# Stage order of the fused MLP phase, placement of the top-k search items in its slots, and the scratch output of the scalar engine's counting pass

A Trainium2 kernel in raw Bass, reviewed for correctness before it was run.

## The reference

~~~python
import numpy as np
import jax
import jax.numpy as jnp
def _softmax(x, axis=-1):
    return jax.nn.softmax(x, axis=axis)
def _gelu(x):
    return jax.nn.gelu(x, approximate=True)
def _silu(x):
    return jax.nn.silu(x)
def _sigmoid(x):
    return jax.nn.sigmoid(x)
def _layernorm(x, axis=-1, eps=1e-05):
    m = jnp.mean(x, axis=axis, keepdims=True)
    v = jnp.var(x, axis=axis, keepdims=True)
    return (x - m) / jnp.sqrt(v + eps)
def _scatter_add(tgt, idx, src, axis=0):
    return tgt.at[idx].add(src)
def _segment_sum(src, seg, n):
    return jax.ops.segment_sum(src, seg, n)
kernel_name = 'mk_hybrid_d1_jaxref_r8_9882a5'
def setup_inputs(seed: int=0):
    np.random.seed(seed)
    _w = jnp.asarray
    def _L0_attn_a_setup():
        import jax, jax.numpy as jnp
        import numpy as np
        import math
        B, L, D, H = (32, 64, 512, 32)
        HD = D // H
        key = jax.random.key(seed)
        ks = jax.random.split(key, 9)
        s = 1.0 / math.sqrt(D)
        return {'x': jax.random.normal(ks[0], (B, L, D), jnp.float32), 'Wq': jax.random.normal(ks[1], (D, D), jnp.float32) * s, 'bq': jax.random.normal(ks[2], (D,), jnp.float32) * s, 'Wk': jax.random.normal(ks[3], (D, D), jnp.float32) * s, 'bk': jax.random.normal(ks[4], (D,), jnp.float32) * s, 'Wv': jax.random.normal(ks[5], (D, D), jnp.float32) * s, 'bv': jax.random.normal(ks[6], (D,), jnp.float32) * s, 'Wo': jax.random.normal(ks[7], (D, D), jnp.float32) * s, 'bo': jax.random.normal(ks[8], (D,), jnp.float32) * s}
    _L0_attn_a_in = _L0_attn_a_setup()
    def _L0_attn_b_setup():
        import jax, jax.numpy as jnp
        import numpy as np
        K_FACTOR = 0.5
        key = jax.random.key(seed)
        k1, k2, k3, k4 = jax.random.split(key, 4)
        B, S, H, I = (1, 256, 512, 1376)
        x = jax.random.normal(k1, (B, S, H), dtype=jnp.float32)
        w_gate = jax.random.normal(k2, (I, H), dtype=jnp.float32) * 0.02
        w_up = jax.random.normal(k3, (I, H), dtype=jnp.float32) * 0.02
        w_down = jax.random.normal(k4, (H, I), dtype=jnp.float32) * 0.02
        return {'x': x, 'w_gate': w_gate, 'w_up': w_up, 'w_down': w_down}
    _L0_attn_b_in = _L0_attn_b_setup()
    def _L0_ffn_setup():
        import jax, jax.numpy as jnp
        import numpy as np
        GROUP_SIZE = 128
        def dequantize(imatrix, scales, zeros, group_size, out_dtype):
            rs = jnp.repeat(scales, group_size, axis=0)
            rz = jnp.repeat(zeros, group_size, axis=0)
            return ((imatrix.astype(rs.dtype) - rz.astype(rs.dtype)) * rs).astype(out_dtype)
        key = jax.random.key(seed)
        ks = jax.random.split(key, 10)
        H, I, G = (512, 1792, GROUP_SIZE)
        B, S = (4, 256)
        x = jax.random.normal(ks[0], (B, S, H), dtype=jnp.float32)
        gate_w = jax.random.randint(ks[1], (H, I), 0, 16, dtype=jnp.int32)
        gate_z = jax.random.randint(ks[2], (H // G, I), 0, 16, dtype=jnp.int32)
        gate_s = jax.random.uniform(ks[3], (H // G, I), dtype=jnp.float32) * 0.01
        up_w = jax.random.randint(ks[4], (H, I), 0, 16, dtype=jnp.int32)
        up_z = jax.random.randint(ks[5], (H // G, I), 0, 16, dtype=jnp.int32)
        up_s = jax.random.uniform(ks[6], (H // G, I), dtype=jnp.float32) * 0.01
        down_w = jax.random.randint(ks[7], (I, H), 0, 16, dtype=jnp.int32)
        down_z = jax.random.randint(ks[8], (I // G, H), 0, 16, dtype=jnp.int32)
        down_s = jax.random.uniform(ks[9], (I // G, H), dtype=jnp.float32) * 0.01
        return {'x': x, 'gate_w': gate_w, 'gate_z': gate_z, 'gate_s': gate_s, 'up_w': up_w, 'up_z': up_z, 'up_s': up_s, 'down_w': down_w, 'down_z': down_z, 'down_s': down_s}
    _L0_ffn_in = _L0_ffn_setup()
    _d = {'L0_attn_a_x': _L0_attn_a_in['x'], 'L0_attn_a_Wq': _L0_attn_a_in['Wq'], 'L0_attn_a_bq': _L0_attn_a_in['bq'], 'L0_attn_a_Wk': _L0_attn_a_in['Wk'], 'L0_attn_a_bk': _L0_attn_a_in['bk'], 'L0_attn_a_Wv': _L0_attn_a_in['Wv'], 'L0_attn_a_bv': _L0_attn_a_in['bv'], 'L0_attn_a_Wo': _L0_attn_a_in['Wo'], 'L0_attn_a_bo': _L0_attn_a_in['bo'], 'L0_attn_b_w_gate': _L0_attn_b_in['w_gate'], 'L0_attn_b_w_up': _L0_attn_b_in['w_up'], 'L0_attn_b_w_down': _L0_attn_b_in['w_down'], 'L0_ffn_gate_w': _L0_ffn_in['gate_w'], 'L0_ffn_gate_z': _L0_ffn_in['gate_z'], 'L0_ffn_gate_s': _L0_ffn_in['gate_s'], 'L0_ffn_up_w': _L0_ffn_in['up_w'], 'L0_ffn_up_z': _L0_ffn_in['up_z'], 'L0_ffn_up_s': _L0_ffn_in['up_s'], 'L0_ffn_down_w': _L0_ffn_in['down_w'], 'L0_ffn_down_z': _L0_ffn_in['down_z'], 'L0_ffn_down_s': _L0_ffn_in['down_s']}
    _x0 = _d['L0_attn_a_x']
    _d['L0_attn_a_x'] = jax.random.normal(jax.random.fold_in(jax.random.key(seed), 1), (2, 1024, 512), dtype=_x0.dtype)
    del _x0
    return _d
def reference(L0_attn_a_x, L0_attn_a_Wq, L0_attn_a_bq, L0_attn_a_Wk, L0_attn_a_bk, L0_attn_a_Wv, L0_attn_a_bv, L0_attn_a_Wo, L0_attn_a_bo, L0_attn_b_w_gate, L0_attn_b_w_up, L0_attn_b_w_down, L0_ffn_gate_w, L0_ffn_gate_z, L0_ffn_gate_s, L0_ffn_up_w, L0_ffn_up_z, L0_ffn_up_s, L0_ffn_down_w, L0_ffn_down_z, L0_ffn_down_s):
    def _L0_attn_a_ref(x, Wq, bq, Wk, bk, Wv, bv, Wo, bo):
        import jax, jax.numpy as jnp
        import numpy as np
        import math
        B, L, D, H = (32, 64, 512, 32)
        HD = D // H
        b, l, d = x.shape
        h, hd = (H, HD)
        q = (x @ Wq.T + bq).reshape(b, l, h, hd).transpose(0, 2, 1, 3)
        k = (x @ Wk.T + bk).reshape(b, l, h, hd).transpose(0, 2, 1, 3)
        v = (x @ Wv.T + bv).reshape(b, l, h, hd).transpose(0, 2, 1, 3)
        scores = jnp.einsum('bhqd,bhkd->bhqk', q, k) / math.sqrt(hd)
        causal = jnp.tril(jnp.ones((l, l), bool))
        scores = jnp.where(causal, scores, -jnp.inf)
        att = jax.nn.softmax(scores, axis=-1)
        out = jnp.einsum('bhqk,bhkd->bhqd', att, v)
        out = out.transpose(0, 2, 1, 3).reshape(b, l, d)
        return out @ Wo.T + bo
    def _L0_attn_b_ref(x, w_gate, w_up, w_down):
        import jax, jax.numpy as jnp
        import numpy as np
        K_FACTOR = 0.5
        s = jax.nn.silu(jnp.einsum('bsh,ih->bsi', x, w_gate))
        B, S, I = s.shape
        k = int(K_FACTOR * I)
        _, idx = jax.lax.top_k(-jnp.abs(s), k)
        flat = s.reshape(B * S, I)
        rows = jnp.arange(B * S)[:, None]
        flat = flat.at[rows, idx.reshape(B * S, k)].set(0.0)
        s = flat.reshape(B, S, I)
        s = s * jnp.einsum('bsh,ih->bsi', x, w_up)
        return jnp.einsum('bsi,hi->bsh', s, w_down)
    def _L0_ffn_ref(x, gate_w, gate_z, gate_s, up_w, up_z, up_s, down_w, down_z, down_s):
        import jax, jax.numpy as jnp
        import numpy as np
        GROUP_SIZE = 128
        def dequantize(imatrix, scales, zeros, group_size, out_dtype):
            rs = jnp.repeat(scales, group_size, axis=0)
            rz = jnp.repeat(zeros, group_size, axis=0)
            return ((imatrix.astype(rs.dtype) - rz.astype(rs.dtype)) * rs).astype(out_dtype)
        dt = x.dtype
        gate_proj = dequantize(gate_w, gate_s, gate_z, GROUP_SIZE, dt)
        up_proj = dequantize(up_w, up_s, up_z, GROUP_SIZE, dt)
        down_proj = dequantize(down_w, down_s, down_z, GROUP_SIZE, dt)
        gate = jax.nn.silu(jnp.dot(x, gate_proj))
        up = jnp.dot(x, up_proj)
        return jnp.dot(gate * up, down_proj)
    x = L0_attn_a_x
    x = x + _L0_attn_a_ref(_layernorm(x, axis=-1), L0_attn_a_Wq, L0_attn_a_bq, L0_attn_a_Wk, L0_attn_a_bk, L0_attn_a_Wv, L0_attn_a_bv, L0_attn_a_Wo, L0_attn_a_bo)
    x = x + _L0_ffn_ref(_layernorm(x, axis=-1), L0_ffn_gate_w, L0_ffn_gate_z, L0_ffn_gate_s, L0_ffn_up_w, L0_ffn_up_z, L0_ffn_up_s, L0_ffn_down_w, L0_ffn_down_z, L0_ffn_down_s)
    x = x + _L0_attn_b_ref(_layernorm(x, axis=-1), L0_attn_b_w_gate, L0_attn_b_w_up, L0_attn_b_w_down)
    x = x + _L0_ffn_ref(_layernorm(x, axis=-1), L0_ffn_gate_w, L0_ffn_gate_z, L0_ffn_gate_s, L0_ffn_up_w, L0_ffn_up_z, L0_ffn_up_s, L0_ffn_down_w, L0_ffn_down_z, L0_ffn_down_s)
    return x
_drawn_inputs = setup_inputs
def setup_inputs(seed=0):
    import zlib
    import numpy as np
    out = dict(_drawn_inputs(seed))
    spreads = {}
    factors = {'L0_attn_a_bq': 8.0, 'L0_attn_a_bk': 8.0}
    for name, (base, spread) in spreads.items():
        noise = np.random.default_rng([zlib.crc32(name.encode()), seed]).standard_normal(out[name].shape)
        drawn = base * np.exp(spread * noise) if base else spread * noise
        out[name] = jnp.asarray(drawn.astype(out[name].dtype))
    for name, factor in factors.items():
        out[name] = (out[name] * factor).astype(out[name].dtype)
    return out
~~~

## The kernel before

This version passed the check below.

Parts that the change does not touch are left out, as marked.

~~~python
import concourse.bass as bass
from concourse import mybir
from contextlib import ExitStack
from dataclasses import dataclass, field
F32 = mybir.dt.float32
F16 = mybir.dt.float16
BF16 = mybir.dt.bfloat16
I32 = mybir.dt.int32
ALU = mybir.AluOpType
ACT = mybir.ActivationFunctionType
AX = mybir.AxisListType
P = 128
B, L, D = 2, 1024, 512
NTOK = B * L
H, HD = 32, 16
KB = D // P
I_FFN = 1792
JB = I_FFN // P
I_TK = 1376
TKC = 4
TKW = I_TK // TKC
TKB = -(-I_TK // P)
KZERO = int(0.5 * I_TK)
EPS = 1e-5
XS = 2.0 ** 11
WS = 2.0 ** 10
QS = 4.0
OS = 2.0 ** 6
HS = 2.0 ** 4
ONES = QS * QS
MASKED = -1.0e30
SCALE = 0.25 / (QS * QS)
# ... lines 33 to 36 left out
def hold_regs(eng, name):
    return [eng.alloc_register(f"{name}_wait{i}") for i in range(3)]
def wait_held(eng, regs, *pairs):
    held = []
# ... lines 41 to 56 left out
def build(nc, x, WqT, bq, WkT, bk, WvT, bv, WoT, bo, wgT, wuT, wdT,
          gate_w, gate_z, gate_s, up_w, up_z, up_s, down_w, down_z, down_s, out):
    dram = lambda name, shape, dt: nc.dram_tensor(name, shape, dt, kind="Internal").ap()
# ... lines 60 to 66 left out
    with ExitStack() as keep:
        sbk = lambda n, s, d: keep.enter_context(nc.sbuf_tensor(n, s, d))
# ... lines 69 to 77 left out
def phase_project(nc, x, WqT, bq, WkT, bk, WvT, bv,
                  gate_w, gate_z, gate_s, up_w, up_z, up_s, ident, w_gate, w_up, q_scr, k_scr, v_scr):
    NCH, TPC = 4, 4
    CW = NTOK // NCH
    SPC = 2 * KB + TPC
    QK_SLOTS = 2 * KB
    with ExitStack() as ctx:
        sb = lambda n, s, d: ctx.enter_context(nc.sbuf_tensor(n, s, d))
        pb = lambda n, s, d: ctx.enter_context(nc.psum_tensor(n, s, d))
        sem = lambda n: ctx.enter_context(nc.semaphore(n))
# ... lines 88 to 102 left out
        PW = I_FFN // 2
# ... lines 104 to 145 left out
        NPIECE = len(pieces)
        SLOTS = NCH * SPC
# ... lines 148 to 150 left out
        RSTD_AT, XN_AT = 2, 4
# ... lines 152 to 203 left out
        def _(act):
# ... lines 205 to 210 left out
            def weight_hi(m):
                act.wait_ge(w_in[m], 16)
                nc.scalar.activation(wqkv[:, m, 0, :, :], w_raw[:, m % 2, :, :], ACT.Copy, scale=WS).then_inc(w_hi, 1)
            def store_qk(n):
                c, u = n // QK_SLOTS, n % QK_SLOTS
# ... lines 216 to 255 left out
        def _(dve):
            def tile_stats(c, t):
# ... lines 258 to 261 left out
                if c == 0:
                    dve.wait_ge(x0_in[t], 16)
                nc.vector.bn_stats(stats[:, t, :], xin[:, c % 2, t, :]).then_inc(st_ok, 1)
            def moments(c):
                for t in range(TPC):
                    dve.wait_ge(st_ok, TPC * c + t + 1)
                    if t == 0:
                        wait(dve, rs_ok, c)
                    nc.vector.bn_aggr(mv[:, t, :], stats[:, t, :]).then_inc(mv_ok, 1)
            def normalise(c, t):
                dve.wait_ge(rs_ok, c + 1)
# ... lines 273 to 302 left out
            dve.wait_ge(b_in, 48)
            nc.vector.tensor_scalar(bias_qk[:, :, :], bias_raw[:, :, :], QS, None, ALU.mult).then_inc(b_ok, 1)
            weight_lo(1)
            weight_lo(2)
# ... lines 307 to 370 left out
def phase_attend(nc, ident, q_scr, k_scr, v_scr, o_scr, down_w, down_z, down_s, w_down, wgT, wuT, wdT, wgu_scr, wd_scr):
    QH = 4
    NQ = B * H // QH
    GPB = H // QH
    QR = QH * HD
    NB = L // P
    KR = 4 * HD
    BANK = 512
# ... lines 379 to 392 left out
    HALF = NB // 2
    assert N1 % 2 == 0 and N2 % 2 == 0
    with ExitStack() as ctx:
        sb = lambda n, s, d: ctx.enter_context(nc.sbuf_tensor(n, s, d))
        pb = lambda n, s, d: ctx.enter_context(nc.psum_tensor(n, s, d))
        sem = lambda n: ctx.enter_context(nc.semaphore(n))
        Q = [sb(f"Q{i}", [KR + 1, QH, L], F16) for i in range(2)]
        K = [sb(f"K{i}", [KR + 1, QH, L], F16) for i in range(2)]
        V = [sb(f"V{i}", [P, NB, QR], F32) for i in range(2)]
# ... lines 402 to 419 left out
        JH, DW = JB // 2, D // 4
# ... lines 421 to 461 left out
        NTK = len(tk_pieces)
        block = ctx.enter_context(nc.Block())
        QK_DMAS = 16 * 7
# ... lines 465 to 520 left out
        def _(pool):
# ... lines 522 to 545 left out
            def split_weights(m):
# ... lines 547 to 550 left out
                wait(pool, tk_st[m % 2], 32 * (m // 2))
                nc.gpsimd.tensor_scalar(raw, raw, WS, None, ALU.mult).then_inc(tk_up, 1)
                pool.wait_ge(tk_up, m + 1)
                nc.gpsimd.tensor_copy(hi, raw).then_inc(tk_hi, 1)
# ... lines 555 to 571 left out
            def split_down(m):
# ... lines 573 to 576 left out
                pool.wait_ge(dq_step, 5 * m + 1)
                nc.gpsimd.tensor_scalar(dq_t[:, :, :], dq_w[:, :, :], WS, None, ALU.mult).then_inc(dq_step, 1)
                pool.wait_ge(dq_step, 5 * m + 2)
                nc.gpsimd.tensor_tensor(dq_t[:, :, :], dq_t[:, :, :], dq_s[:, :, :], ALU.mult).then_inc(dq_step, 1)
# ... lines 581 to 598 left out
        def _(pe):
# ... lines 600 to 649 left out
            def output_transpose(n):
# ... lines 651 to 653 left out
                tr.then_inc(ot_ok, 1)
            def slot(n, h, i, first=False, last=False):
                hn = h + 1 if i else h
                for kind, a, b in order:
# ... lines 658 to 681 left out
        def _(act):
# ... lines 683 to 687 left out
            def exp(n, u):
# ... lines 689 to 693 left out
                scores = s2[u % 2][:, :].rearrange("p (j q) -> p j q", j=j1 - j0)[:, :, 0:w]
                nc.scalar.activation(pr[:, kb % 2, j0:j1, 0:w], scores, ACT.Exp, scale=SCALE).then_inc(e2_ok, 1)
            def slot(n, first=False):
                for kind, a, b in order:
                    if kind == "shifted":
# ... lines 699 to 706 left out
        def _(dve):
            def maxima(n, h, i, u):
# ... lines 709 to 711 left out
                nc.vector.tensor_reduce(dst, s1[u % 2][:, 0:(j1 - j0) * w].rearrange("p (j k) -> p j k", k=w),
                                        AX.X, ALU.max).then_inc(r1_ok, 1)
            def maxima_end(n, h, i):
                dve.wait_ge(r1_ok, (N1 + 1) * n + N1)
                nc.vector.tensor_tensor(mx[:, :, HALF:NB], mx[:, :, HALF:NB], mx2[:, :, :], ALU.max).then_inc(mx_ok, 1)
                dve.wait_ge(s1_ok, (N1 + 1) * (n + 1))
                hp, ip = (h, 0) if i else (h - 1, 1)
                wait(dve, m_in[1 - i], 16 * (h if i == 0 else h + 1))
                nc.vector.tensor_scalar(mxT[:, :], s1[0][0:QH * NB, 0:P], -1.0 / ONES, None, ALU.mult).then_inc(r1_ok, 1)
            def divide(n, h, i):
                dve.wait_ge(ot_ok, n + 1)
# ... lines 723 to 732 left out
            maxima_end(0, 0, 0)
            def slot(n, h, i, first=False):
                hn = h + 1 if i else h
                for kind, a, b in order:
# ... lines 737 to 748 left out
def attend_order(units1, units2, NB, QH, BANK):
    HOP = 80
    LEAD = 300
    NS = 3
    L = NB * P
# ... lines 754 to 822 left out
def phase_output(nc, x, WoT, bo, ident, o_scr, x1_scr):
    NT = NTOK // P
    with ExitStack() as ctx:
        sb = lambda n, s, d: ctx.enter_context(nc.sbuf_tensor(n, s, d))
        pb = lambda n, s, d: ctx.enter_context(nc.psum_tensor(n, s, d))
        sem = lambda n: ctx.enter_context(nc.semaphore(n))
# ... lines 829 to 833 left out
        X = sb("cX", [P, NT, D], F32)
# ... lines 835 to 900 left out
        def _(act):
# ... lines 902 to 907 left out
            for t in range(NT):
                act.wait_ge(tr_ok, t + 1)
                wait(act, mm_ok, t - 1)
                nc.scalar.activation(oT[:, t % 2, 0, :, :], ptr[t % 2][:, :, :], ACT.Copy, scale=OS).then_inc(hi_ok, 1)
                if t == 0:
                    for k in range(KB):
                        act.wait_ge(w_ld[k], 16)
                        nc.scalar.activation(w[:, 0, k, :], w_raw[:, k, :], ACT.Copy, scale=WS).then_inc(w_hi, 1)
                if t >= 2:
                    store(t - 2)
# ... lines 918 to 946 left out
def phase_mlp(nc, ident, w_gate, w_up, w_down, wgu_scr, wd_scr, x1_scr, out):
    TPC = 2
    NC = NTOK // P // TPC
    CW = TPC * P
    NBITS = N_BITS
    UNSCALE = 1.0 / (XS * WS)
    GU = TKC * TPC
    DB = 3
    DG = -(-TKB // DB)
    DU = TPC * DG
    RING = 4
    XR = 5
    NDT = 3
    assert 2 * KZERO == I_TK
    ROWS_LAST = I_TK - (TKB - 1) * P
    GF = max(CW, TKW)
    with ExitStack() as ctx:
        sb = lambda n, s, d: ctx.enter_context(nc.sbuf_tensor(n, s, d))
        pb = lambda n, s, d: ctx.enter_context(nc.psum_tensor(n, s, d))
        sem = lambda n: ctx.enter_context(nc.semaphore(n))
        X = sb("X", [P, XR, TPC, D], F32)
# ... lines 968 to 978 left out
        T = sb("T", [P, TPC], I32)
        TF = T[:, :].bitcast(F32)
# ... lines 981 to 995 left out
        def tile_of(c, t):
            return X[:, c % XR, t, :]
        class Norm:
            def __init__(self, name):
                self.xT = sb(f"xT_{name}", [P, 2, KB, CW], F16)
                self.stats = sb(f"stats_{name}", [P, TPC, 6], F32)
                self.mv = sb(f"mv_{name}", [P, TPC, 2], F32)
                self.rstd = sb(f"rstd_{name}", [P, TPC], F32)
# ... lines 1004 to 1016 left out
            def statistics(self, dve, n, c):
                wait(dve, self.xn_ok, TPC * n)
                nc.vector.memset(self.carrier[:, 0:1], 0.0)
                for t in range(TPC):
                    nc.vector.bn_stats(self.stats[:, t, :], tile_of(c, t)).then_inc(self.stats_ok, 1)
                dve.wait_ge(self.stats_ok, TPC * (n + 1))
                nc.vector.memset(self.carrier[:, 1:2], 0.0)
                for t in range(TPC):
                    nc.vector.bn_aggr(self.mv[:, t, :], self.stats[:, t, :]).then_inc(self.mv_ok, 1)
                dve.wait_ge(self.mv_ok, TPC * (n + 1))
                nc.vector.tensor_scalar(self.rstd[:, :], self.mv[:, :, 1], EPS, XS ** -2, ALU.add, ALU.mult
# ... lines 1028 to 1044 left out
            def on_scalar(self, act, n):
                for t in range(TPC):
                    act.wait_ge(self.tr_ok, TPC * n + t + 1)
                    nc.scalar.activation(self.xT[:, 0, :, t * P:(t + 1) * P], tr[t][:, :, :], ACT.Copy
                                         ).then_inc(self.hi_ok, 1)
        norms = {"f1": Norm("f1"), "g": Norm("g"), "f2": Norm("f2")}
        cst = sem("d_cst")
        half_ok = sem("d_half_ok")
# ... lines 1053 to 1070 left out
        f_ok = sem("f_ok")
        hm_ok = sem("hm_ok")
        dt_ok = sem("dt_ok")
        dh_ok = sem("dh_ok")
        dl_ok = sem("dl_ok")
        dm_ok = sem("dm_ok")
        o_st = sem("o_st")
        stages = mlp_stages(NC, GU, DU)
        def ring_count(s, gates, downs):
            return 32 * gates + (32 if s == RING - 1 else 16) * downs
        block = ctx.enter_context(nc.Block())
        @block.sync
        def _(sp):
# ... lines 1084 to 1088 left out
            def load_g(k, over):
                for f in range(2 * TKC):
                    if f == RING + 2:
                        for s in over:
                            store(s)
                            if s.c + XR < NC:
                                load_x(s.c + XR)
                    c, m, r = f // 2, f % 2, f % RING
# ... lines 1097 to 1104 left out
            def load_d(k):
                for d in range(DG):
                    if k + 1 < NC:
                        wait(sp, gm_ok, GU * (k + 1) + TPC * (3 + d // 2))
                    else:
                        wait(sp, dm_ok, DU * (k - 1) + DG + d + 1)
                    full = min(DB, TKB - 1 - DB * d)
                    sp.dma_start(ring[:, d, 0:full * 2 * D].rearrange("p (j w) -> p j w", j=full),
                                 wd_scr[DB * d:DB * d + full].rearrange("j p a d -> p j (a d)")).then_inc(ring_in[d], 16)
# ... lines 1114 to 1122 left out
            over = []
            for s in stages:
                if s.kind == "gates":
                    load_g(s.c, over)
                    over = []
                elif s.kind == "down":
                    load_d(s.c)
                elif s.kind == "f2":
                    over.append(s)
            for s in over:
                store(s)
            sp.wait_ge(o_st, 16 * NC)
        @block.gpsimd
        def _(pool):
# ... lines 1137 to 1142 left out
            def mask(k, t):
                pool.wait_ge(f_ok, FIN * k + FIN_KEPT[t])
                nc.gpsimd.tensor_tensor(pp[k % 2][:, t, :], pp[k % 2][:, t, :], kept[t][:, :], ALU.mult
                                        ).then_inc(hm_ok, 1)
            norms["f1"].on_pool(pool, 0)
            for b in range(NBITS):
                i = NBITS - 1 - b
                nc.gpsimd.memset(pow2[:, i:i + 1], float(2 ** b)).then_inc(cst, 1)
                nc.gpsimd.memset(nextb[:, i:i + 1], 2 ** (b - 1) if b else 0).then_inc(cst, 1)
            for s in stages:
                for n, slot in enumerate(s.slots):
                    if s.kind in ("f1", "f2"):
                        low(s.f, n)
                    for name, use, _c in slot.stats:
                        norms[name].on_pool(pool, use)
                    for k, item in slot.items:
                        for t in range(TPC):
                            if item == NBITS + FIN_KEPT[t] - 1:
                                mask(k, t)
                for name, use, _c in s.after:
                    norms[name].on_pool(pool, use)
        @block.tensor
        def _(pe):
            def block_of(s, j):
# ... lines 1167 to 1172 left out
                for w, bank in ((w_gate, ga[j % 2]), (w_up, ub[j % 2])):
                    ops = [(a, k, b) for k in range(KB) for a, b in ((0, 0), (0, 1), (1, 0))]
                    for n, (a, k, b) in enumerate(ops):
                        m = nc.tensor.matmul(bank[:, 0:CW], w[:, a, k, j * P:(j + 1) * P], norm.xT[:, b, k, :],
                                             start=(n == 0), stop=(n == len(ops) - 1))
                m.then_inc(gu_ok, 1)
            def product(s, j):
# ... lines 1180 to 1187 left out
            def gate_unit(s, v):
# ... lines 1189 to 1194 left out
                for m in range(2):
# ... lines 1196 to 1199 left out
                    ops = [(a, kb, b) for kb in range(KB) for a, b in ((0, 0), (0, 1), (1, 0))]
                    for n, (a, kb, b) in enumerate(ops):
                        mm = nc.tensor.matmul((ga, ub)[m][v % 2][:, 0:TKW], norms["g"].xT[:, a, kb, t * P:(t + 1) * P],
                                              wr[:, b, kb, :], start=(n == 0), stop=(n == len(ops) - 1))
                mm.then_inc(gm_ok, 1)
            def turn(s, v):
                k, t, d = s.c, v // DG, v % DG
                if d == 0:
                    pe.wait_ge(hm_ok, TPC * k + t + 1)
                wait(pe, dl_ok, DU * k + v - 1)
                for n, j in enumerate(range(DB * d, min(DB * (d + 1), TKB))):
                    w = min(P, I_TK - j * P)
                    m = nc.tensor.transpose(tr[v % 2][0:w, n, :], pp[k % 2][:, t, j * P:j * P + w], ident[:, :])
                m.then_inc(dt_ok, 1)
            def product_tk(s, v):
# ... lines 1215 to 1217 left out
                if t == 0:
                    pe.wait_ge(ring_in[d], ring_count(d, s.gates_done, k + 1))
                for n, j in enumerate(range(DB * d, min(DB * (d + 1), TKB))):
                    w = min(P, I_TK - j * P)
                    wr = ring[0:w, d, n * 2 * D:(n + 1) * 2 * D].rearrange("p (a d) -> p a d", a=2)
                    for a, b in ((0, 0), (0, 1), (1, 0)):
                        m = nc.tensor.matmul(acc[t][:, :], dT[v % NDT][0:w, a, n, :], wr[:, b, :],
                                             start=(j == 0 and a == 0 and b == 0), stop=(j == TKB - 1 and a == 1))
                m.then_inc(dm_ok, 1)
            norms["f1"].on_tensor(pe, 0)
            left = None
            for s in stages:
                if s.kind == "down":
                    for name, use in s.before:
                        pe.wait_ge(norms[name].lo_ok, TPC * (use + 1))
                    turn(s, 0)
                    turn(s, 1)
                    if left:
                        product(left, JB - 2)
                        product(left, JB - 1)
                        left = None
                for n, slot in enumerate(s.slots):
                    for name, use, _c in slot.turns:
                        norms[name].on_tensor(pe, use)
                    if s.kind in ("f1", "f2"):
                        block_of(s, n)
                        if n >= 2:
                            product(s, n - 2)
                    elif s.kind == "gates":
                        gate_unit(s, n)
                    else:
                        pe.wait_ge(dl_ok, DU * s.c + n + 1)
                        if n + 2 < DU:
                            turn(s, n + 2)
                        product_tk(s, n)
                    if left and n < 2:
                        product(left, JB - 2 + n)
                left = s if s.kind in ("f1", "f2") else None
                if left and s.alone:
                    product(left, JB - 2)
                    product(left, JB - 1)
                    left = None
                for name, use, _c in s.after:
                    norms[name].on_tensor(pe, use)
        @block.scalar
        def _(act):
            nc.scalar.preload_act_table(ACT.Silu)
            def signs(k, i):
                if i:
                    act.wait_ge(u_ok, NBITS * k + i)
                else:
                    act.wait_ge(t0_ok, k + 1)
                    wait(act, hm_ok, TPC * k)
                wait(act, p_ok, NBITS * k + i)
                nc.scalar.activation(kept[1][:, :], ax[k % 2][:, 1, :], ACT.Sign, scale=-1.0, bias=TF[:, 1:2],
                                     accum_out=cnt[:, 1:2]).then_inc(c1_ok, 1)
            def silu(s, j):
                act.wait_ge(gu_ok, JB * s.f + j + 1)
                wait(act, h_ok, JB * s.f + j - 1)
                nc.scalar.activation(g[j % 2][:, 0:CW], ga[j % 2][:, 0:CW], ACT.Silu, scale=UNSCALE).then_inc(si_ok, 1)
            def high(s, j):
                act.wait_ge(h_ok, JB * s.f + j + 1)
                wait(act, dn_ok, JB * s.f + j - 1)
                nc.scalar.activation(hT[j % 2][:, 0, :], h[j % 2][:, :], ACT.Copy).then_inc(hh_ok, 1)
            def gate_parts(s, v):
                k, c, t = s.c, v // TPC, v % TPC
                if v == 0:
                    wait(act, f_ok, FIN * (k - 1))
                act.wait_ge(gm_ok, GU * k + v + 1)
                wait(act, gp_ok, GU * k + v - 1)
                wait(act, ab_ok, GU * k + v - 1)
                nc.scalar.activation(g[v % 2][:, 0:TKW], ga[v % 2][:, 0:TKW], ACT.Silu, scale=UNSCALE).then_inc(gs_ok, 1)
                act.wait_ge(gs_ok, GU * k + v + 1)
                nc.scalar.activation(ax[k % 2][:, t, c * TKW:(c + 1) * TKW], g[v % 2][:, 0:TKW], ACT.Abs
                                     ).then_inc(ab_ok, 1)
            def turned(s, v):
                act.wait_ge(dt_ok, DU * s.c + v + 1)
                if v == 0:
                    act.wait_ge(dn_ok, JB * s.ffns_done)
                wait(act, dm_ok, DU * s.c + v - NDT + 1)
                for rows, n0, n1_ in split_rows(v % DG):
                    m = nc.scalar.activation(dT[v % NDT][0:rows, 0, n0:n1_, :], tr[v % 2][0:rows, n0:n1_, :], ACT.Copy)
                    m.then_inc(dh_ok, 1)
            norms["f1"].on_scalar(act, 0)
            for s in stages:
                for n, slot in enumerate(s.slots):
                    for name, use, _c in slot.turns:
                        norms[name].on_scalar(act, use)
                    bits = [(k, item) for k, item in slot.items if item < NBITS]
                    if s.kind in ("f1", "f2"):
                        silu(s, n)
                        for k, i in bits[:1]:
                            signs(k, i)
                        high(s, n)
                        bits = bits[1:]
                    elif s.kind == "gates":
                        gate_parts(s, n)
                    else:
                        turned(s, n)
                    for k, i in bits:
                        signs(k, i)
                if s.kind == "gates":
                    act.wait_ge(ab_ok, GU * (s.c + 1))
                for name, use, _c in s.after:
                    norms[name].on_scalar(act, use)
        @block.vector
        def _(dve):
            def first_trials(k):
                dve.wait_ge(ab_ok, GU * (k + 1))
                wait(dve, f_ok, FIN * k)
                nc.vector.memset(TF[:, :], 2.0).then_inc(t0_ok, 1)
            def search(k, i):
                n = NBITS * k + i
                wait(dve, u_ok, n)
                if i == 0:
                    dve.wait_ge(t0_ok, k + 1)
                nc.vector.tensor_scalar(junk[:, :], ax[k % 2][:, 0, :], TF[:, 0:1], -float(KZERO), ALU.is_lt, ALU.add,
                                        accum_out=cnt[:, 0:1]).then_inc(c0_ok, 1)
                dve.wait_ge(c0_ok, n + 1)
                dve.wait_ge(c1_ok, n + 1)
                nc.vector.tensor_scalar(pat[:, :], cnt[:, :], 0.0, pow2[:, i:i + 1], ALU.is_ge, ALU.mult).then_inc(p_ok, 1)
                dve.wait_ge(p_ok, n + 1)
                nc.vector.scalar_tensor_tensor(out=T[:, :], in0=pat[:, :], scalar=nextb[:, i:i + 1], in1=T[:, :],
                                               op0=ALU.bitwise_xor, op1=ALU.bitwise_xor).then_inc(u_ok, 1)
            def finish(k, n):
                t1 = TF[:, 1:2]
                wait(dve, f_ok, FIN * k + n)
                if n == 0:
                    dve.wait_ge(u_ok, NBITS * (k + 1))
                t, m = (0, n) if n < FIN_KEPT[0] else (1, n - FIN_KEPT[0])
                if t == 0 and m == 0:
                    op = nc.vector.tensor_copy(thr[:, 0:1], TF[:, 0:1])
                elif t == 1 and m == 0:
                    op = nc.vector.scalar_tensor_tensor(out=succ[:, :], in0=t1, scalar=2.0 ** -24 * (1 + 2.0 ** -10),
                                                        in1=t1, op0=ALU.mult, op1=ALU.add)
                elif t == 1 and m == 1:
                    op = nc.vector.tensor_tensor(step[:, :], succ[:, :], t1, ALU.subtract)
                elif t == 1 and m == 2:
                    op = nc.vector.tensor_scalar(junk[:, :], ax[k % 2][:, 1, :], succ[:, :], 0.0, ALU.is_lt, ALU.add,
                                                 accum_out=below[:, :])
                elif t == 1 and m == 3:
                    op = nc.vector.tensor_scalar(below[:, :], below[:, :], float(KZERO), None, ALU.is_lt)
                elif t == 1 and m == 4:
                    op = nc.vector.scalar_tensor_tensor(out=thr[:, 1:2], in0=step[:, :], scalar=below[:, :], in1=t1,
                                                        op0=ALU.mult, op1=ALU.add)
                else:
                    m -= 1 if t == 0 else 5
                    a, th, kp = ax[k % 2][:, t, :], thr[:, t:t + 1], kept[t][:, :]
                    if m == 0:
                        op = nc.vector.tensor_scalar(junk[:, :], a, th, 0.0, ALU.is_lt, ALU.add,
# ... lines 1368 to 1371 left out
                    elif m == 2:
                        op = nc.vector.tensor_scalar(junk[:, :], a, th, None, ALU.is_equal)
                    elif m == 3:
                        if k:
                            dve.wait_ge(hm_ok, TPC * (k - 1) + t + 1)
                        op = nc.vector.tensor_tensor_scan(kp, junk[:, :], junk[:, :], 0.0, ALU.add, ALU.max)
                    elif m == 4:
                        op = nc.vector.scalar_tensor_tensor(out=kp, in0=kp, scalar=nties[:, t:t + 1], in1=junk[:, :],
# ... lines 1380 to 1403 left out
            def take_in(s, t):
                if s.kind == "down":
                    dve.wait_ge(dm_ok, DU * s.c + DG * (t + 1))
                else:
# ... lines 1408 to 1410 left out
            def statistics(name, use, c, after):
                if after is not None:
                    dve.wait_ge(xa_ok, TPC * (after.user + 1))
                else:
                    dve.wait_ge(x_in[c % XR], 16 * (c // XR + 1))
                norms[name].statistics(dve, use, c)
            statistics("f1", 0, 0, None)
            norms["f1"].normalise(dve, 0, 0)
            norms["f1"].low_parts(dve, 0)
            dve.wait_ge(cst, 2 * NBITS)
            for s in stages:
                for n, slot in enumerate(s.slots):
                    if s.kind in ("f1", "f2"):
                        inner(s, n)
                    elif s.kind == "gates":
                        gate_product(s, n)
                    else:
                        turned_low(s, n)
                    for done, t in slot.taken:
                        take_in(done, t)
                    for name, use, c in slot.stats:
                        statistics(name, use, c, s.source(name, c))
                    for name, use, c in slot.scaled:
                        norms[name].normalise(dve, use, c)
                    for name, use, _c in slot.lows:
                        norms[name].low_parts(dve, use)
                    for k, item in slot.items:
                        if item == 0:
                            first_trials(k)
                        if item < NBITS:
                            search(k, item)
                        else:
                            finish(k, item - NBITS)
                for done, t in s.taken_after:
                    take_in(done, t)
                for name, use, c in s.after:
                    statistics(name, use, c, s.source(name, c))
                    norms[name].normalise(dve, use, c)
                    norms[name].low_parts(dve, use)
N_CHUNKS = NTOK // P // 2
FIN = 18
FIN_KEPT = (7, 18)
N_BITS = 31
def split_rows(d):
    blocks = min(3, TKB - 3 * d)
    if 3 * d + blocks == TKB:
        return [(P, 0, blocks - 1), (I_TK - (TKB - 1) * P, blocks - 1, blocks)]
    return [(P, 0, blocks)]
@dataclass
class Slot:
    taken: list = field(default_factory=list)
    stats: list = field(default_factory=list)
    scaled: list = field(default_factory=list)
    turns: list = field(default_factory=list)
    lows: list = field(default_factory=list)
    items: list = field(default_factory=list)
@dataclass
class Stage:
    kind: str
    c: int
    slots: list
    f: int = 0
    user: int = 0
    gates_done: int = 0
    downs_done: int = 0
    ffns_done: int = 0
    norm: str = ""
    use: int = 0
    alone: bool = False
    before: list = field(default_factory=list)
    after: list = field(default_factory=list)
    taken_after: list = field(default_factory=list)
    sources: dict = field(default_factory=dict)
    def source(self, name, c):
        return self.sources.get((name, c))
def mlp_order(NC):
    order = [("f1", 0), ("gates", 0), ("f1", 1), ("f1", 2), ("gates", 1), ("down", 0)]
    for k in range(1, NC - 3):
        order += [("f1", k + 2), ("f2", k - 1), ("gates", k + 1), ("down", k)]
    order += [("f1", NC - 1), ("gates", NC - 2), ("down", NC - 3)]
    order += [("f2", NC - 4), ("gates", NC - 1), ("down", NC - 2)]
    return order + [("f2", NC - 3), ("f2", NC - 2), ("down", NC - 1), ("f2", NC - 1)]
def mlp_stages(NC, GU, DU):
    lengths = {"f1": JB, "f2": JB, "gates": GU, "down": DU}
    stages = [Stage(kind, c, [Slot() for _ in range(lengths[kind])]) for kind, c in mlp_order(NC)]
    at = {(s.kind, s.c): n for n, s in enumerate(stages)}
    f = user = gates = downs = 0
    for s in stages:
        s.f, s.user, s.gates_done, s.downs_done, s.ffns_done = f, user, gates, downs, f
        f += s.kind in ("f1", "f2")
        user += s.kind != "gates"
        gates += s.kind == "gates"
        downs += s.kind == "down"
    uses = {"f1": 0, "g": 0, "f2": 0}
    for p, s in enumerate(stages):
        if s.kind == "down":
            continue
        source = {"f1": None, "gates": ("f1", s.c), "f2": ("down", s.c)}[s.kind]
        host = p - 1 if p and stages[p - 1].kind != "down" else p - 2
        apart = source is not None and at[source] == p - 1
        if s.kind == "gates":
            s.norm = "g"
        else:
            s.norm = "f1" if s.kind == "f1" else "f2"
            if host >= 0 and not apart and stages[host].norm == s.norm:
                s.norm = "f2" if s.norm == "f1" else "f1"
        s.use = uses[s.norm]
        uses[s.norm] += 1
        if p == 0:
            continue
        where = stages[p - 1 if apart else host]
        where.sources[s.norm, s.c] = None if source is None else stages[at[source]]
        entry = (s.norm, s.use, s.c)
        if apart:
            where.after, where.alone = [entry], True
        else:
            a, b, e = (1, 2, 5) if where.kind != "gates" else (2, 3, 5)
            where.slots[a].stats = [entry]
            where.slots[b].scaled = [entry]
            where.slots[e].turns = [entry]
            where.slots[e].lows = [entry]
    hosted = ("f1", 0)
    for s in stages:
        if s.kind == "down":
            s.before = [hosted]
        for name, use, _c in [entry for slot in s.slots for entry in slot.lows] + s.after:
            hosted = (name, use)
    for s, after in zip(stages, stages[1:] + [None]):
        if s.kind == "down":
            s.slots[DU - 2].taken.append((s, 0))
            if s.after:
                s.taken_after = [(s, 1)]
            else:
                after.slots[0].taken.append((s, 1))
        elif s.kind != "gates":
            if after is None or s.alone:
                s.alone = True
                s.taken_after = [(s, 0), (s, 1)]
            else:
                after.slots[0 if after.kind == "down" else 1].taken += [(s, 0), (s, 1)]
    spans = {"f1": 3860, "f2": 3860, "gates": 3460, "down": 1800}
    evictions = {"f1": 430, "f2": 430, "gates": 530, "down": 460}
    costs = [2450] * N_BITS + [80, 1740, 150, 950, 3180, 1650, 1900, 250, 250, 1740, 150, 150, 1740, 150, 950, 3180,
                               1650, 1900]
    for k in range(NC):
        first = at["gates", k] + 1
        own = [(slot, spans[s.kind], evictions[s.kind] + 700 * len(slot.taken) + 1800 * len(slot.stats)
                + 1100 * len(slot.scaled) + 1400 * len(slot.lows))
               for s in stages[first:at["down", k]] for slot in s.slots][:-2]
        length = sum(span for _slot, span, _duty in own)
        work = sum(duty for _slot, _span, duty in own) + sum(costs)
        item = passed = done = 0
        for slot, span, duty in own:
            passed += span
            done += duty
            while item < len(costs) and (done + costs[item] // 2) * length <= passed * work:
                slot.items.append((k, item))
                done += costs[item]
                item += 1
        own[-1][0].items += [(k, n) for n in range(item, len(costs))]
    return stages
def kernel(**inputs):
    import numpy as np
    import concourse.bacc as bacc
    from concourse.bass_utils import run_bass_kernel_spmd
    nc = bacc.Bacc("TRN2", target_bir_lowering=False, num_devices=1)
    a = {k.replace("L0_", ""): np.asarray(v) for k, v in inputs.items()}
    arrays = {"x": a["attn_a_x"].reshape(NTOK, D)}
    for n in "qkvo":
        arrays[f"W{n}T"] = a[f"attn_a_W{n}"].T
        arrays[f"b{n}"] = a[f"attn_a_b{n}"]
    for n in "qk":
        arrays[f"b{n}"] = arrays[f"b{n}"].reshape(KB, P).T
    arrays["wgT"] = a["attn_b_w_gate"].T
    arrays["wuT"] = a["attn_b_w_up"].T
    arrays["wdT"] = a["attn_b_w_down"].T
    for n in ("gate", "up", "down"):
        for f in "wzs":
            arrays[f"{n}_{f}"] = a[f"ffn_{n}_{f}"]
    arrays = {k: np.ascontiguousarray(v) for k, v in arrays.items()}
    aps = {k: nc.dram_tensor(f"in_{k}", v.shape, mybir.dt.from_np(v.dtype), kind="ExternalInput").ap()
           for k, v in arrays.items()}
    out = nc.dram_tensor("out", (NTOK, D), F32, kind="ExternalOutput").ap()
    build(nc, out=out, **aps)
    r = run_bass_kernel_spmd(nc, [{f"in_{k}": v for k, v in arrays.items()}], core_ids=[0])
    return r.results[0]["out"].reshape(B, L, D)
~~~

## The change

The change spreads the bisection work of the top-k more evenly over the MLP phase. `mlp_order` now puts most second feed-forward stages between `gates k+1` and `down k`. One global budget replaces the per-chunk placement of items, so a chunk's search can start as soon as its own gates stage is over, even before the previous chunk's down stage. To allow that, the Sign pass uses `kept[0]` as its throwaway output and waits only for the first mask of the previous chunk. A chunk's first Sign pass is issued after `high` in a feed-forward slot.

~~~diff
--- before.py
+++ after.py
@@ -1266,11 +1266,11 @@
                 if i:
                     act.wait_ge(u_ok, NBITS * k + i)
                 else:
                     act.wait_ge(t0_ok, k + 1)
-                    wait(act, hm_ok, TPC * k)
+                    wait(act, hm_ok, TPC * k - 1)
                 wait(act, p_ok, NBITS * k + i)
-                nc.scalar.activation(kept[1][:, :], ax[k % 2][:, 1, :], ACT.Sign, scale=-1.0, bias=TF[:, 1:2],
+                nc.scalar.activation(kept[0][:, :], ax[k % 2][:, 1, :], ACT.Sign, scale=-1.0, bias=TF[:, 1:2],
                                      accum_out=cnt[:, 1:2]).then_inc(c1_ok, 1)
             def silu(s, j):
                 act.wait_ge(gu_ok, JB * s.f + j + 1)
                 wait(act, h_ok, JB * s.f + j - 1)
@@ -1305,12 +1305,11 @@
                         norms[name].on_scalar(act, use)
                     bits = [(k, item) for k, item in slot.items if item < NBITS]
                     if s.kind in ("f1", "f2"):
                         silu(s, n)
-                        for k, i in bits[:1]:
-                            signs(k, i)
+                        if bits and bits[0][1]:
+                            signs(*bits.pop(0))
                         high(s, n)
-                        bits = bits[1:]
                     elif s.kind == "gates":
                         gate_parts(s, n)
                     else:
                         turned(s, n)
@@ -1482,15 +1481,21 @@
     taken_after: list = field(default_factory=list)
     sources: dict = field(default_factory=dict)
     def source(self, name, c):
         return self.sources.get((name, c))
+FFN_ALONE = (3, 6)
 def mlp_order(NC):
-    order = [("f1", 0), ("gates", 0), ("f1", 1), ("f1", 2), ("gates", 1), ("down", 0)]
-    for k in range(1, NC - 3):
-        order += [("f1", k + 2), ("f2", k - 1), ("gates", k + 1), ("down", k)]
-    order += [("f1", NC - 1), ("gates", NC - 2), ("down", NC - 3)]
-    order += [("f2", NC - 4), ("gates", NC - 1), ("down", NC - 2)]
-    return order + [("f2", NC - 3), ("f2", NC - 2), ("down", NC - 1), ("f2", NC - 1)]
+    ffns = [("f1", 1), ("f1", 2)]
+    for k in range(NC - 3):
+        ffns += [("f1", k + 3), ("f2", k)]
+    ffns += [("f2", NC - 3), ("f2", NC - 2)]
+    order = [("f1", 0), ("gates", 0)]
+    for k in range(NC):
+        first, second = ffns[0], ffns[1] if k not in FFN_ALONE else None
+        ffns = ffns[1 if second is None else 2:]
+        order += [first, ("gates", k + 1), second] if k else [first, second, ("gates", k + 1)]
+        order.append(("down", k))
+    return [s for s in order if s and s != ("gates", NC)] + [("f2", NC - 1)]
 def mlp_stages(NC, GU, DU):
     lengths = {"f1": JB, "f2": JB, "gates": GU, "down": DU}
     stages = [Stage(kind, c, [Slot() for _ in range(lengths[kind])]) for kind, c in mlp_order(NC)]
     at = {(s.kind, s.c): n for n, s in enumerate(stages)}
@@ -1551,24 +1556,30 @@
     spans = {"f1": 3860, "f2": 3860, "gates": 3460, "down": 1800}
     evictions = {"f1": 430, "f2": 430, "gates": 530, "down": 460}
     costs = [2450] * N_BITS + [80, 1740, 150, 950, 3180, 1650, 1900, 250, 250, 1740, 150, 150, 1740, 150, 950, 3180,
                                1650, 1900]
-    for k in range(NC):
-        first = at["gates", k] + 1
-        own = [(slot, spans[s.kind], evictions[s.kind] + 700 * len(slot.taken) + 1800 * len(slot.stats)
-                + 1100 * len(slot.scaled) + 1400 * len(slot.lows))
-               for s in stages[first:at["down", k]] for slot in s.slots][:-2]
-        length = sum(span for _slot, span, _duty in own)
-        work = sum(duty for _slot, _span, duty in own) + sum(costs)
-        item = passed = done = 0
-        for slot, span, duty in own:
-            passed += span
-            done += duty
-            while item < len(costs) and (done + costs[item] // 2) * length <= passed * work:
-                slot.items.append((k, item))
-                done += costs[item]
-                item += 1
-        own[-1][0].items += [(k, n) for n in range(item, len(costs))]
+    first, last = at["gates", 0] + 1, at["down", NC - 1]
+    own = [(p, slot, spans[s.kind], evictions[s.kind] + 700 * len(slot.taken) + 1800 * len(slot.stats)
+            + 1100 * len(slot.scaled) + 1400 * len(slot.lows))
+           for p, s in enumerate(stages[first:last], first) for slot in s.slots]
+    items = [(k, n) for k in range(NC) for n in range(len(costs))]
+    budget = 0
+    for n, (p, slot, span, duty) in enumerate(own):
+        rate = 0
+        for k in range(NC):
+            ahead = [(l, d) for q, _slot, l, d in own[n:] if q < at["down", k]][:-2]
+            left = sum(costs[item] for c, item in items if c <= k)
+            if left and ahead:
+                rate = max(rate, (left + sum(d for _l, d in ahead)) / sum(l for l, _d in ahead))
+        budget = min(budget + span * rate - duty, 2500)
+        while items and p > at["gates", items[0][0]]:
+            k, item = items[0]
+            left = sum(q < at["down", k] for q, _slot, _l, _d in own[n:])
+            if budget < costs[item] // 2 and left > 3:
+                break
+            slot.items.append(items.pop(0))
+            budget -= costs[item]
+    assert not items
     return stages
 def kernel(**inputs):
     import numpy as np
     import concourse.bacc as bacc
~~~

## The check

The check is the build for the chip, then a run in the instruction-level simulator with its race detector on. The run must end, and the outputs must be finite and agree with the reference within bounds. The ways it can end:

A. it passes
B. a data race: two accesses to the same memory (SBUF, PSUM or DRAM) that nothing orders, a PSUM bank conflict among them
C. a semaphore race: a wait that different increments can meet, or an increment or clear that is not ordered with a wait and can change what the wait sees
D. deadlock or hang: instructions wait on each other for ever, whether the build finds the cycle, the simulator stops, or the run times out
E. NaN or inf turns up in an output or on the way
F. wrong values: finite, but they differ from the reference by more than the check allows
G. a read of memory that was never written or still holds another tile's data, or an access out of bounds
H. the build refuses the kernel: no space, an operand or instruction that the hardware rules do not allow, or a check of the builder such as low-precision accumulation
I. the chip stops the program with an error

## The review, before the run

**Stage order.** With NC = 8 the new order is:
- f1 0, g0, f1 1, f1 2, g1, d0
- f1 3, g2, f2 0, d1
- f1 4, g3, f2 1, d2
- f1 5, g4, d3
- f2 2, g5, f1 6, d4
- f2 3, g6, f1 7, d5
- f2 4, g7, d6
- f2 5, f2 6, d7, f2 7

That is 32 stages, each once. Every gates k follows f1 k, and every f2 k follows down k. The 14 entries of `ffns` are used as 2+2+2+1+2+2+1+2.

**Weight ring.** The order of gates and down among themselves is unchanged (g0 g1 d0 g2 d1 … g7 d6 d7). So `ring_count` and the `gm_ok` and `dm_ok` waits of `load_d` keep their meaning.

**X ring (5 slots).** x5 is loaded in `load_g(3)` after the store of f2 0, and its statistics run in f2 1. x6 is loaded in g4 and used in g5. x7 is loaded in g5 and used in g6. In g5 the store of f2 2 at `f == RING + 2` needs a take-in from DVE slot 1. That needs only gate units 0 and 1, so no cycle forms.

**xa_ok.** Take-ins must follow `user` order. A feed-forward stage before a down is taken in at down slot 0, and the down's own at slot 6 and, except for down 7, the next slot 0. The order holds. f2 6 → down 7 already used this path.

**Norms.** A feed-forward stage now hosts a norm across a down (f1 4 in f2 0, f2 3 in f1 6). The names differ from the host's, and f2 6 flips to "f1". No `xT` is rewritten before its last matmuls, because tensor work completes in program order. `tr` is protected by `s.before` and its `lo_ok` wait before `turn(s, 0)`. The per-slot `dl_ok` waits protect it afterwards.

**kept[0].** Its writers are ACT Sign and DVE finish; its reader on another engine is Pool `mask(k, 0)`.
- Chunk k's first Sign waits `hm_ok >= 2k-1`, which is exactly `mask(k-1, 0)`.
- Later Signs are chained through `u_ok`.
- DVE writes `kept[0]` only after `c1_ok` for all 31 bits.
- `mask(k-1, 1)` may still be pending, but it reads `kept[1]`, which ACT no longer touches.
- For k = 0 the target is -1; other calls of `wait` already pass -1.

**Search state.** `first_trials` waits `f_ok >= 18k`, so T, thr and cnt are free. `ax` is guarded by `wait(act, f_ok, FIN * (k - 1))`, and that chunk still finishes before its down stage. Adjacent chunks alternate the halves of `pp` and `ax`.

**Deadlock.** The risky case is one feed-forward slot holding `mask(k-1, 0)` and `(k, 0)`. Pool runs `low` before the mask, and `low` consumes the result of `high`. A Sign that waited for the mask ahead of `high` would close a cycle. The test `bits[0][1]` moves bit 0 behind `high`, and a preceding `(k-1, 30)` may still go first. In gates slots Pool has no `low`. In down k the PE waits for `hm_ok` before `product(left, 12)`, but items are forced out by the third-last slot. Those masks do not need that product.

**Placement.** At `left <= 3` every remaining item of the head chunk is placed. The last three slots before down k always come after gates k. `assert not items` therefore holds, and item order stays by chunk.

**Gates → feed-forward.** This transition now also occurs at g2, g3, g5 and g6; before it occurred only at g0. ACT waits `ab_ok` at the end of gates. The PE guard on `ga` and `ub` is in the unshown part of `block_of`. It already had to cover g0 → f1 1, presumably through counts on the stage.

Numerics, shapes and dtypes are unchanged. Least trust: that hidden guard in `block_of`, then the shared slot of mask and first Sign.

A 87%, B 4%, C 1%, D 5%, E 0.5%, F 1%, G 0.5%, H 1%, I 0%.

Forecast: A.

## The result

The version passed the check.

## An earlier try

An earlier version of this change deadlocked:

~~~text
DeadlockException: Deadlock detected!
simulate(): machine quiescent with 54 timeline(s) still parked — deadlock:
  core 0 I-16234: parked on SemWait { wait: SyncWait { sync_type: semaphore, id: 244, ant_name: Some("hm_ok"), wait_mode: sem_ge_imm, wait_value: Some(2), wait_reg: None }, receive_overhead_ns: 4 }
  core 0 I-19117: parked on SemWait { wait: SyncWait { sync_type: semaphore, id: 240, ant_name: Some("c1_ok"), wait_mode: sem_ge_imm, wait_value: Some(32), wait_reg: None }, receive_overhead_ns: 7 }
  core 0 I-19119: parked on DeviceAcquire { device: Engine { engine: DVE, component: WAIT_STAGE }, role: OTHER, parts: DeviceParts { mask: 65535, mode: 0 } }
  core 0 I-19121: parked on DeviceAcquire { device: Engine { engine: DVE, component: WAIT_STAGE }, role: OTHER, parts: DeviceParts { mask: 65535, mode: 0 } }
  core 0 I-4951: parked on SemWait { wait: SyncWait { sync_type: semaphore, id: 248, ant_name: Some("dm_ok"), wait_mode: sem_ge_imm, wait_value: Some(5), wait_reg: None }, receive_overhead_ns: 0 }
[cut]
~~~

From that version to this one:

~~~diff
--- before.py
+++ after.py
@@ -1261,21 +1261,21 @@
                     norms[name].on_tensor(pe, use)
         @block.scalar
         def _(act):
             nc.scalar.preload_act_table(ACT.Silu)
             def signs(k, i):
                 if i:
                     act.wait_ge(u_ok, NBITS * k + i)
                 else:
                     act.wait_ge(t0_ok, k + 1)
-                    wait(act, hm_ok, TPC * k)
+                    wait(act, hm_ok, TPC * k - 1)
                 wait(act, p_ok, NBITS * k + i)
-                nc.scalar.activation(kept[1][:, :], ax[k % 2][:, 1, :], ACT.Sign, scale=-1.0, bias=TF[:, 1:2],
+                nc.scalar.activation(kept[0][:, :], ax[k % 2][:, 1, :], ACT.Sign, scale=-1.0, bias=TF[:, 1:2],
                                      accum_out=cnt[:, 1:2]).then_inc(c1_ok, 1)
             def silu(s, j):
                 act.wait_ge(gu_ok, JB * s.f + j + 1)
                 wait(act, h_ok, JB * s.f + j - 1)
                 nc.scalar.activation(g[j % 2][:, 0:CW], ga[j % 2][:, 0:CW], ACT.Silu, scale=UNSCALE).then_inc(si_ok, 1)
             def high(s, j):
                 act.wait_ge(h_ok, JB * s.f + j + 1)
                 wait(act, dn_ok, JB * s.f + j - 1)
                 nc.scalar.activation(hT[j % 2][:, 0, :], h[j % 2][:, :], ACT.Copy).then_inc(hh_ok, 1)
@@ -1300,22 +1300,21 @@
                     m.then_inc(dh_ok, 1)
             norms["f1"].on_scalar(act, 0)
             for s in stages:
                 for n, slot in enumerate(s.slots):
                     for name, use, _c in slot.turns:
                         norms[name].on_scalar(act, use)
                     bits = [(k, item) for k, item in slot.items if item < NBITS]
                     if s.kind in ("f1", "f2"):
                         silu(s, n)
-                        for k, i in bits[:1]:
-                            signs(k, i)
+                        if bits and bits[0][1]:
+                            signs(*bits.pop(0))
                         high(s, n)
-                        bits = bits[1:]
                     elif s.kind == "gates":
                         gate_parts(s, n)
                     else:
                         turned(s, n)
                     for k, i in bits:
                         signs(k, i)
                 if s.kind == "gates":
                     act.wait_ge(ab_ok, GU * (s.c + 1))
                 for name, use, _c in s.after:
@@ -1487,25 +1486,21 @@
 def mlp_order(NC):
     ffns = [("f1", 1), ("f1", 2)]
     for k in range(NC - 3):
         ffns += [("f1", k + 3), ("f2", k)]
     ffns += [("f2", NC - 3), ("f2", NC - 2)]
     order = [("f1", 0), ("gates", 0)]
     for k in range(NC):
         first, second = ffns[0], ffns[1] if k not in FFN_ALONE else None
         ffns = ffns[1 if second is None else 2:]
-        order.append(first)
-        if k + 1 < NC:
-            order.append(("gates", k + 1))
-        if second:
-            order.append(second)
+        order += [first, ("gates", k + 1), second] if k else [first, second, ("gates", k + 1)]
         order.append(("down", k))
-    return order + [("f2", NC - 1)]
+    return [s for s in order if s and s != ("gates", NC)] + [("f2", NC - 1)]
 def mlp_stages(NC, GU, DU):
     lengths = {"f1": JB, "f2": JB, "gates": GU, "down": DU}
     stages = [Stage(kind, c, [Slot() for _ in range(lengths[kind])]) for kind, c in mlp_order(NC)]
     at = {(s.kind, s.c): n for n, s in enumerate(stages)}
     f = user = gates = downs = 0
     for s in stages:
         s.f, s.user, s.gates_done, s.downs_done, s.ffns_done = f, user, gates, downs, f
         f += s.kind in ("f1", "f2")
         user += s.kind != "gates"
@@ -1556,39 +1551,39 @@
             if after is None or s.alone:
                 s.alone = True
                 s.taken_after = [(s, 0), (s, 1)]
             else:
                 after.slots[0 if after.kind == "down" else 1].taken += [(s, 0), (s, 1)]
     spans = {"f1": 3860, "f2": 3860, "gates": 3460, "down": 1800}
     evictions = {"f1": 430, "f2": 430, "gates": 530, "down": 460}
     costs = [2450] * N_BITS + [80, 1740, 150, 950, 3180, 1650, 1900, 250, 250, 1740, 150, 150, 1740, 150, 950, 3180,
                                1650, 1900]
-    own = [(s, n, spans[s.kind], evictions[s.kind] + 700 * len(slot.taken) + 1800 * len(slot.stats)
+    first, last = at["gates", 0] + 1, at["down", NC - 1]
+    own = [(p, slot, spans[s.kind], evictions[s.kind] + 700 * len(slot.taken) + 1800 * len(slot.stats)
             + 1100 * len(slot.scaled) + 1400 * len(slot.lows))
-           for s in stages[at["gates", 0] + 1:at["down", NC - 1]] for n, slot in enumerate(s.slots)]
-    length = sum(span for _s, _n, span, _duty in own)
-    work = sum(duty for _s, _n, _span, duty in own) + NC * sum(costs)
+           for p, s in enumerate(stages[first:last], first) for slot in s.slots]
     items = [(k, n) for k in range(NC) for n in range(len(costs))]
-    passed = done = 0
-    for s, n, span, duty in own:
-        passed += span
-        done += duty
-        here = stages.index(s)
-        after = stages[here + 1]
-        while items:
+    budget = 0
+    for n, (p, slot, span, duty) in enumerate(own):
+        rate = 0
+        for k in range(NC):
+            ahead = [(l, d) for q, _slot, l, d in own[n:] if q < at["down", k]][:-2]
+            left = sum(costs[item] for c, item in items if c <= k)
+            if left and ahead:
+                rate = max(rate, (left + sum(d for _l, d in ahead)) / sum(l for l, _d in ahead))
+        budget = min(budget + span * rate - duty, 2500)
+        while items and p > at["gates", items[0][0]]:
             k, item = items[0]
-            if here <= at["gates", k]:
+            left = sum(q < at["down", k] for q, _slot, _l, _d in own[n:])
+            if budget < costs[item] // 2 and left > 3:
                 break
-            due = after == stages[at["down", k]] and n >= len(s.slots) - 3
-            if not due and (done + costs[item] // 2) * length > passed * work * 1.04:
-                break
-            s.slots[n].items.append(items.pop(0))
-            done += costs[item]
+            slot.items.append(items.pop(0))
+            budget -= costs[item]
     assert not items
     return stages
 def kernel(**inputs):
     import numpy as np
     import concourse.bacc as bacc
     from concourse.bass_utils import run_bass_kernel_spmd
     nc = bacc.Bacc("TRN2", target_bir_lowering=False, num_devices=1)
     a = {k.replace("L0_", ""): np.asarray(v) for k, v in inputs.items()}
     arrays = {"x": a["attn_a_x"].reshape(NTOK, D)}
~~~

## Which parts matter

Each of these was run through the same check:

- the change without its part at lines 1270 to 1272 (from `wait(act, hm_ok, TPC * k)`) of the kernel before: passed the check
- the change without its part at lines 1309 to 1312 (from `for k, i in bits[:1]:`) of the kernel before: passed the check
- the change without its part at lines 1486 to 1492 (from `def mlp_order(NC):`) of the kernel before: passed the check

## Why

The change lets chunk k's search start while chunk k-1 still owes its last mask. Three places carry the risk.

**Throwaway output of the Sign pass.** `mask(k-1, 0)` on Pool reads `kept[0]` and gives increment 2k-1 of `hm_ok`. `mask(k-1, 1)` reads `kept[1]` and gives increment 2k.
- The first Sign of chunk k now writes `kept[0]` behind `wait(act, hm_ok, TPC * k - 1)`, which is exactly the first mask.
- Later Signs follow through `u_ok`.
- Vector's `finish` rewrites `kept[0]` only after `search` has waited for `c1_ok` at all 31 bits.
- The new count needs the new buffer. `kept[1]` with the new count would let the Sign overwrite what the second mask may still read (not run). `kept[1]` with the old count is the first left-out run, and it passed.

**Sign, `high`, `low` and mask in one slot.** The earlier try shows this danger.
- Vector was parked on `c1_ok` for 32, which is `search(1, 0)`. It needs the increment of `signs(1, 0)`.
- Another instruction was parked on `hm_ok` for 2. In that version `TPC * k` gives 2 for `signs(1, 0)`, where 2 means `mask(0, 1)`.
- In a feed-forward slot of that version ScalarE's code ran `silu`, then this Sign, then `high`. Pool's code runs `low`, then the mask.
- If `low` needs the result of `high` (its body is left out), ScalarE waits for the mask, Pool waits for `high`, and the mask stands behind `low`.
- That order had `f1 2` between `gates 1` and `down 0`, so chunk 0's last item and chunk 1's first could meet in a slot of `f1 2`.

**What now keeps them apart.** Several parts do.
- For k = 0 the order is f1 1, f1 2, gates 1, down 0. With `p > at["gates", items[0][0]]`, chunk 1 starts in `down 0` at the earliest, where Pool has no `low`.
- `if bits and bits[0][1]:` puts a chunk's first Sign behind `high`.
- The relaxed count asks only for the mask at item 37, not the one at item 48.
- `budget = min(budget + span * rate - duty, 2500)` also separates them. Item 48 costs 1900, so at most 600 remains, and item 0 needs 2450 // 2 = 1225. At that point `left` counts towards the next down stage and is far above 3. By this count item 48 and the next chunk's item 0 never share a slot; item 37 is further away still.

The left-out runs agree: the version passed without the count and buffer edit, without the bit-0 edit, and without the new order. In the old order `gates k+1` stands directly before `down k`, so the search of every chunk after the first starts in a down stage at the earliest anyway. No one of these three parts is needed by itself for the check.

**Placement.** At `left <= 3` every remaining item of the head chunk is placed. `mask` for chunk k is therefore in the code by the third-last slot before `down k`, ahead of `turn(s, 0)`, which waits on `hm_ok`.

**Not settled.** No run leaves out two of these parts together, or the budget cap. The earlier try differs in all of them at once, so it does not say which cured it. The listing is cut and names no engine at its semaphore waits, so the owner of the `hm_ok` and `dm_ok` waits is a reading; `turn` on the PE also waits for 2 on `hm_ok` in `down 0`. The guard on `ga` and `ub` in `block_of` is left out; the pass speaks for it.

## On a chip

The new count on `hm_ok` needs Pool's masks to complete in issue order; the Trainium skill's page "TensorE: Matmul & The Clock Gate" calls GPSIMD strict FIFO per Q7 core, which supports that. The page "VectorE: DVE Perf Modes" of the Trainium skill names a trn2 bug in which high-rate semaphore increments from one engine can deadlock another, and this phase increments densely from several engines. Whether the simulator models that bug is shown nowhere, and no chip run is shown.

## The review in hindsight

The forecast was right. The deciding step was the paragraph on deadlock: it named the cycle of Sign, `high`, `low` and mask that best fits the earlier try's stop, and the line that takes bit 0 out of it.

A check is missing at "The risky case is one feed-forward slot holding `mask(k-1, 0)` and `(k, 0)`." The review did not check whether the placement can produce that slot. The budget is capped at 2500, and items 38 to 48 cost 12110 together. Placing item 37 leaves at most 600, and any forced run of the rest drives the budget far below the 1225 that item 0 needs. The case cannot arise, and the run without the bit-0 edit passed. The review thus credited one guard where the placement arithmetic already closed the case.

Its doubt about the guard on `ga` and `ub` was fair, since those lines are left out.

## What to carry to other kernels

When work of one iteration may start before the previous one has finished, write down for each slot the program order of every engine, and look for a wait placed ahead of the instruction that the other engine needs first; the earlier try's listing fits such a wait. When a scratch buffer is moved, check its semaphore count again, and work out which increment belongs to that buffer's last reader. When items are placed by a computed budget, work out from its cap and costs which items can share a slot before judging a guard necessary, and work it out again when they change; here three parts could each be left out alone and the check still passed.
